# A change to a kernel

A Trainium2 kernel in Tile. Each change is traced through the code before it is run; then its result is given, and at the end why.

## The inputs

From the reference program:

~~~python
kernel_name = 'mk_adj_preln_d2_adj_512_a450c2'
def setup_inputs(seed: int = 0):
    np.random.seed(seed)
    _w = jnp.asarray
    def _rec_inputs():
        import jax
        import jax.numpy as jnp
        _gk = jax.random.key(seed)
        x = -0.0002928 + 1 * jax.random.normal(jax.random.fold_in(_gk, 1), (128, 128, 512), jnp.float32)
        _a = jax.random.bernoulli(jax.random.fold_in(_gk, 2), 0.03125, (128, 128, 128))
        _a = jnp.logical_or(_a, jnp.swapaxes(_a, -1, -2))
        _a = jnp.logical_or(_a, jnp.eye(128, dtype=bool))
        _af = _a.astype(jnp.float32)
        _af = _af * jax.random.uniform(jax.random.fold_in(_gk, 3), (128, 128, 128), jnp.float32, 0.05, 1)
        adj = _af
        _nm = jnp.ones((128, 128), dtype=bool)
        nodemask = jnp.where(_nm, 1.0, 0.0).astype(jnp.float32)
        return x, adj, nodemask
    x, adj, nodemask = _rec_inputs()
    def _L0_gnn_setup():
        import jax, jax.numpy as jnp
        import numpy as np
        B, N, DIN, DOUT, K = (4, 2048, 512, 512, 3)
        key = jax.random.key(seed)
        ks = jax.random.split(key, 8)
        X = jax.random.normal(ks[0], (B, N, DIN), dtype=jnp.float32)
        A = jax.random.uniform(ks[1], (B, N, N), dtype=jnp.float32)
        Wv = jax.random.normal(ks[2], (DIN, DOUT), dtype=jnp.float32) * 0.02
        bv = jax.random.normal(ks[3], (DOUT,), dtype=jnp.float32) * 0.02
        aw = jax.random.normal(ks[4], (2 * DOUT, 1), dtype=jnp.float32) * 0.05
        ab = jax.random.normal(ks[5], (1,), dtype=jnp.float32) * 0.05
        Wk = jax.random.normal(ks[6], (K, DIN, DOUT), dtype=jnp.float32) * 0.02
        bk = jax.random.normal(ks[7], (K, DOUT), dtype=jnp.float32) * 0.02
        return {'X': X, 'A': A, 'Wv': Wv, 'bv': bv, 'aw': aw, 'ab': ab, 'Wk': Wk, 'bk': bk}
    _L0_gnn_all = _L0_gnn_setup()
    _L0_gnn_in = {k: v for k, v in _L0_gnn_all.items() if k in ('Wv', 'bv', 'aw', 'ab', 'Wk', 'bk', )}
    del _L0_gnn_all
    def _L1_gnn_setup():
        import jax, jax.numpy as jnp
        import numpy as np
        B, N, IN_DIM, ATT_DIM = (2, 8192, 512, 512)
        key = jax.random.key(seed)
        k1, k2, k3, k4 = jax.random.split(key, 4)
        X = jax.random.normal(k1, (B, N, IN_DIM), dtype=jnp.float32)
        adj = jax.random.uniform(k2, (B, N, N), dtype=jnp.float32)
        mask = jnp.ones((B, N), dtype=jnp.float32)
        Wqk = jax.random.normal(k3, (IN_DIM, 2 * ATT_DIM), dtype=jnp.float32) / np.sqrt(IN_DIM)
        Wv = jax.random.normal(k4, (IN_DIM, IN_DIM), dtype=jnp.float32) / np.sqrt(IN_DIM)
        return {'X': X, 'adj': adj, 'mask': mask, 'Wqk': Wqk, 'Wv': Wv}
    _L1_gnn_all = _L1_gnn_setup()
    _L1_gnn_in = {k: v for k, v in _L1_gnn_all.items() if k in ('Wqk', 'Wv', )}
    del _L1_gnn_all
    return {
        "x": x,
        "adj": adj,
        "nodemask": nodemask,
        "L0_gnn_Wv": _L0_gnn_in["Wv"],
        "L0_gnn_bv": _L0_gnn_in["bv"],
        "L0_gnn_aw": _L0_gnn_in["aw"],
        "L0_gnn_ab": _L0_gnn_in["ab"],
        "L0_gnn_Wk": _L0_gnn_in["Wk"],
        "L0_gnn_bk": _L0_gnn_in["bk"],
        "L1_gnn_Wqk": _L1_gnn_in["Wqk"],
        "L1_gnn_Wv": _L1_gnn_in["Wv"],
    }
~~~

## The kernel

This version passes the check below.

~~~python
from contextlib import ExitStack
import concourse.bass as bass
import concourse.tile as tile
from concourse import mybir
from concourse.masks import make_identity
from concourse._compat import with_exitstack
FP = mybir.dt.float32
AF = mybir.ActivationFunctionType
OP = mybir.AluOpType
AX = mybir.AxisListType
@with_exitstack
def kernel_body(
    ctx: ExitStack,
    tc: tile.TileContext,
    x: bass.AP,
    adj: bass.AP,
    nodemask: bass.AP,
    wv0: bass.AP,
    bv0: bass.AP,
    aw: bass.AP,
    ab: bass.AP,
    wk: bass.AP,
    bk: bass.AP,
    wqk: bass.AP,
    wv1: bass.AP,
    out: bass.AP,
):
    nc = tc.nc
    B, N, D = x.shape
    K = wk.shape[0]
    P = 128
    DC = D // P
    HC = DC // 2
    HD = D // 2
    G = 2
    S32 = 32
    Q = P // S32
    NP = B // G
    EPS = 1e-5
    assert N == P and B <= P and B % G == 0 and D == 4 * P and K == 3
    const = ctx.enter_context(tc.tile_pool(name="const", bufs=1))
    loads = ctx.enter_context(tc.tile_pool(name="loads", bufs=3))
    front = ctx.enter_context(tc.tile_pool(name="front", bufs=2))
    small = ctx.enter_context(tc.tile_pool(name="small", bufs=3))
    ps_m = ctx.enter_context(tc.tile_pool(name="ps_m", bufs=4, space=bass.MemoryType.PSUM))
    ps_t = ctx.enter_context(tc.tile_pool(name="ps_t", bufs=4, space=bass.MemoryType.PSUM))
    setup_ctx = ExitStack()
    setup = setup_ctx.enter_context(tc.tile_pool(name="setup", bufs=1))
    late = {}
    def bcast(ap, offset, n):
        return bass.AP(tensor=ap.tensor, offset=ap.offset + offset, ap=[[0, P], [1, n]])
    xg, ag = {}, {}
    def load(p):
        s = slice(p * G, (p + 1) * G)
        xg[p] = loads.tile([P, G, D], FP, name="xg")
        nc.sync.dma_start(xg[p], x[s].rearrange("b n d -> n b d"))
        ag[p] = loads.tile([P, G, N], FP, name="ag")
        nc.sync.dma_start(ag[p], adj[s].rearrange("b n m -> n b m"))
    nc.scalar.preload_act_table_set("natural_log_exp_and_others")
    load(0)
    uctx = ExitStack()
    upool = uctx.enter_context(tc.tile_pool(name="upool", bufs=1))
    aw_bc = upool.tile([P, 2, D], FP, name="aw_bc")
    nc.sync.dma_start(aw_bc.rearrange("p a d -> p (a d)"), bcast(aw, 0, 2 * D))
    wv0_sb = upool.tile([P, DC, D], FP, name="wv0_sb")
    nc.sync.dma_start(wv0_sb, wv0.rearrange("(c p) o -> p c o", p=P))
    bv_bc = upool.tile([P, D], FP, name="bv_bc")
    nc.sync.dma_start(bv_bc, bcast(bv0, 0, D))
    ab_bc = setup.tile([P, 1], FP, name="ab_bc")
    nc.sync.dma_start(ab_bc, bcast(ab, 0, 1))
    nm = setup.tile([B, N], FP, name="nm")
    nc.sync.dma_start(nm, nodemask)
    def block0(pool, name, kh, nh):
        t = pool.tile([P, K, HC, HD], FP, name=name)
        for k in range(K):
            src = wk[k, kh * HD:(kh + 1) * HD, nh * HD:(nh + 1) * HD]
            nc.sync.dma_start(t[:, k], src.rearrange("(c p) o -> p c o", p=P))
        return t
    b11 = block0(const, "b11", 0, 0)
    b12 = block0(setup, "b12", 0, 1)
    b22 = block0(const, "b22", 1, 1)
    b21 = block0(const, "b21", 1, 0)
    bk_bc = []
    for k in range(K):
        bk_bc.append(setup.tile([P, D], FP, name=f"bk{k}_bc"))
        nc.sync.dma_start(bk_bc[k], bcast(bk, k * D, D))
    load(1)
    e = {}
    for kh in range(2):
        for nh in range(2):
            pool = setup if (kh, nh) == (0, 1) else const
            e[kh, nh] = pool.tile([P, HC, 2, HD], FP, name=f"e{kh}{nh}")
            src = wv1[kh * HD:(kh + 1) * HD, nh * HD:(nh + 1) * HD]
            nc.sync.dma_start(e[kh, nh][:, :, 1, :], src.rearrange("(c p) o -> p c o", p=P))
    ident = const.tile([P, P], FP, name="ident")
    make_identity(nc, ident)
    eps = const.tile([P, 1], FP, name="eps")
    nc.vector.memset(eps, EPS)
    def spread(dst, col):
        nc.tensor.transpose(dst, col.to_broadcast([P, P]), ident)
    u_bc = const.tile([P, 2, D], FP, name="u_bc")
    ucol = setup.tile([P, 2, DC], FP, name="ucol")
    ccol = setup.tile([P, 2], FP, name="ccol")
    for a in range(2):
        for c in range(DC):
            junk = front.tile([P, D], FP, name="junk", bufs=1)
            nc.vector.scalar_tensor_tensor(junk, wv0_sb[:, c, :], 1.0, aw_bc[:, a, :],
                                           op0=OP.mult, op1=OP.mult, accum_out=ucol[:, a, c:c + 1])
        pu = ps_t.tile([P, DC, P], FP, name="pt")
        for c in range(DC):
            spread(pu[:, c, :], ucol[:, a, c:c + 1])
        nc.vector.tensor_copy(u_bc[:, a, :], pu.rearrange("p c i -> p (c i)"))
        junk = front.tile([P, D], FP, name="junk", bufs=1)
        nc.vector.scalar_tensor_tensor(junk, bv_bc, 1.0, aw_bc[:, a, :],
                                       op0=OP.mult, op1=OP.mult, accum_out=ccol[:, a:a + 1])
    cz = const.tile([P, 1], FP, name="cz")
    nc.vector.tensor_scalar(cz, ccol[:, 0:1], ccol[:, 1:2], ab_bc, op0=OP.add, op1=OP.add)
    maskT = const.tile([P, B], FP, name="maskT")
    wscale = const.tile([P, B], FP, name="wscale")
    pm = ps_t.tile([P, DC, P], FP, name="pt")
    nc.tensor.transpose(pm[:, 0, :B], nm, ident[:B, :B])
    nc.vector.tensor_copy(maskT, pm[:, 0, :B])
    nc.vector.tensor_scalar(wscale, maskT, float(D) ** -0.5, None, op0=OP.mult)
    def combine(b11, b12, b21, b22, name, shape):
        t = [const.tile([P] + shape, FP, name=f"{name}{i}") for i in range(1, 5)]
        nc.vector.tensor_sub(t[0], b12, b11)
        nc.vector.tensor_sub(t[1], b22, t[0])
        nc.vector.tensor_sub(t[2], b22, b12)
        nc.vector.tensor_sub(t[3], b21, t[1])
        return dict(zip((5, 6, 7, 4, 1, 2, 3), t + [b11, b21, b22]))
    right0 = combine(b11, b12, b21, b22, "t", [K, HC, HD])
    bsum = const.tile([P, D], FP, name="bsum")
    nc.vector.tensor_add(bsum, bk_bc[0], bk_bc[1])
    nc.vector.tensor_add(bsum, bsum, bk_bc[2])
    uctx.close()
    wpool = setup_ctx.enter_context(tc.tile_pool(name="wpool", bufs=2))
    right1 = {}
    def score_matrix():
        pm = [ps_m.tile([P, D], FP, name="pm") for _ in range(DC)]
        for o in range(DC):
            wt = []
            for a in range(2):
                w = wpool.tile([P, DC, P], FP, name=f"w{a}")
                at = a * D + o * P
                nc.sync.dma_start(w, wqk[:, at:at + P].rearrange("(c p) o -> p c o", p=P))
                p = ps_t.tile([P, DC, P], FP, name="pt")
                for c in range(DC):
                    nc.tensor.transpose(p[:, c, :], w[:, c, :], ident)
                t = wpool.tile([P, D], FP, name=f"wt{a}")
                (nc.vector.tensor_copy if a else nc.scalar.copy)(t, p.rearrange("p c i -> p (c i)"))
                wt.append(t)
            for c in range(DC):
                nc.tensor.matmul(pm[c], wt[0][:, c * P:(c + 1) * P], wt[1],
                                 start=(o == 0), stop=(o == DC - 1))
        for c in range(DC):
            for nh in range(2):
                nc.scalar.copy(e[c // HC, nh][:, c % HC, 0, :], pm[c][:, nh * HD:(nh + 1) * HD])
        right1.update(combine(e[0, 0], e[0, 1], e[1, 0], e[1, 1], "f", [HC, 2, HD]))
    def norm_relu(src, name, pool):
        mv = small.tile([P, G, 2], FP, name="mv")
        for j in range(G):
            st = small.tile([P, 6], FP, name="st")
            nc.vector.bn_stats(st, src[:, j, :])
            nc.vector.bn_aggr(mv[:, j, :], st)
        mean, var = mv[:, :, 0], mv[:, :, 1]
        r = small.tile([P, 6, G], FP, name="r")
        nc.scalar.activation(r[:, 0], var, AF.Ln, bias=eps)
        nc.scalar.activation(r[:, 1], r[:, 0], AF.Exp, scale=-0.5)
        nc.vector.tensor_mul(r[:, 2], r[:, 1], r[:, 1])
        nc.vector.scalar_tensor_tensor(r[:, 3], var, EPS, r[:, 2], op0=OP.add, op1=OP.mult)
        nc.vector.tensor_scalar(r[:, 4], r[:, 3], -0.5, 1.5, op0=OP.mult, op1=OP.add)
        rs = small.tile([P, 2, G], FP, name="rs")
        nc.vector.tensor_mul(rs[:, 0], r[:, 1], r[:, 4])
        nc.vector.scalar_tensor_tensor(rs[:, 1], mean, -1.0, rs[:, 0], op0=OP.mult, op1=OP.mult)
        h = pool.tile([P, G, D], FP, name=name)
        for j in range(G):
            nc.scalar.activation(h[:, j, :], src[:, j, :], AF.Relu,
                                 bias=rs[:, 1, j:j + 1], scale=rs[:, 0, j:j + 1])
        return h
    H, S, X, SX, AT, T, TT, X1, H2, X2, SX2 = ({} for _ in range(11))
    def norm0(p):
        if p + 1 < NP and p + 1 not in xg:
            load(p + 1)
        h = H[p] = norm_relu(xg[p], "h", front)
        s = S[p] = small.tile([P, G, 2], FP, name="s")
        for j in range(G):
            for a in range(2):
                junk = front.tile([P, D], FP, name="junk", bufs=1)
                nc.vector.scalar_tensor_tensor(junk, h[:, j, :], 1.0, u_bc[:, a, :], op0=OP.mult,
                                               op1=OP.mult, accum_out=s[:, j, a:a + 1])
    def transposed(h, dst):
        hv = front.tile([P, G, D], FP, name="hv", bufs=1)
        for j in range(G):
            nc.vector.transpose(hv[:, j, :], h[:, j, :])
        v = hv.rearrange("p g (c f b) -> p f (g c) b", f=Q, b=S32)
        for n in range(Q):
            for f in range(Q):
                nc.sync.dma_start(dst[f * S32:(f + 1) * S32, :, n * S32:(n + 1) * S32],
                                  v[n * S32:(n + 1) * S32, f])
    def attention(p):
        a, s = ag.pop(p), S.pop(p)
        pz = ps_t.tile([P, DC, P], FP, name="pt")
        for j in range(G):
            spread(pz[:, j, :], s[:, j, 0:1])
        z = front.tile([P, G, N], FP, name="z")
        for j in range(G):
            nc.vector.tensor_scalar(z[:, j, :], pz[:, j, :], s[:, j, 1:2], cz, op0=OP.add, op1=OP.add)
        nc.vector.scalar_tensor_tensor(z, z, 0.2, z, op0=OP.mult, op1=OP.max)
        ex = front.tile([P, G, N], FP, name="ex")
        nc.scalar.activation(ex, z, AF.Exp)
        d = small.tile([P, 2, G], FP, name="d")
        for j in range(G):
            nc.vector.scalar_tensor_tensor(ex[:, j, :], ex[:, j, :], 1.0, a[:, j, :], op0=OP.mult,
                                           op1=OP.mult, accum_out=d[:, 0, j:j + 1])
        nc.vector.tensor_scalar(d[:, 0], d[:, 0], 1e-12, None, op0=OP.add)
        nc.vector.reciprocal(d[:, 1], d[:, 0])
        t = T[p] = front.tile([P, G, N], FP, name="t")
        for j in range(G):
            nc.vector.tensor_scalar(t[:, j, :], ex[:, j, :], d[:, 1, j:j + 1], None, op0=OP.mult)
        pa = ps_t.tile([P, DC, P], FP, name="pt")
        for j in range(G):
            nc.tensor.transpose(pa[:, j, :], a[:, j, :], ident)
        AT[p] = front.tile([P, G, N], FP, name="aT", bufs=3)
        for j in range(G):
            b = p * G + j
            nc.scalar.activation(AT[p][:, j, :], pa[:, j, :], AF.Copy, scale=maskT[:, b:b + 1])
    def t_transposed(p):
        t, tt = T.pop(p), front.tile([P, G, 2, N], FP, name="tt")
        pt = ps_t.tile([P, DC, P], FP, name="pt")
        for j in range(G):
            nc.tensor.transpose(pt[:, j, :], t[:, j, :], ident)
        nc.scalar.copy(tt[:, :, 0, :], pt[:, :G, :])
        pt = ps_t.tile([P, DC, P], FP, name="pt")
        for j in range(G):
            nc.tensor.matmul(pt[:, j, :], t[:, j, :], tt[:, j, 0, :], start=True, stop=True)
        nc.scalar.copy(tt[:, :, 1, :], pt[:, :G, :])
        TT[p] = tt
    def propagate(p):
        h, tt = H.pop(p), TT.pop(p)
        for j in range(G):
            for kh in range(2):
                pt = ps_t.tile([P, HC, 2, N], FP, name="pt")
                for c in range(HC):
                    at = (kh * HC + c) * P
                    nc.tensor.matmul(pt[:, c].rearrange("p k n -> p (k n)"), h[:, j, at:at + P],
                                     tt[:, j].rearrange("p k n -> p (k n)"), start=True, stop=True)
                nc.scalar.copy(X[p][:, 1:3, j, kh].rearrange("p k c n -> p c k n"), pt)
    def left_sums(a, pool, name, width):
        s = pool.tile([P, 4] + width, FP, name=name, bufs=1)
        nc.vector.tensor_add(s[:, 0], a[1, 0], a[1, 1])
        nc.vector.tensor_sub(s[:, 1], s[:, 0], a[0, 0])
        nc.vector.tensor_sub(s[:, 2], a[0, 0], a[1, 0])
        nc.vector.tensor_sub(s[:, 3], a[0, 1], s[:, 1])
        return dict(zip((5, 6, 7, 3, 1, 2, 4),
                        [s[:, 0], s[:, 1], s[:, 2], s[:, 3], a[0, 0], a[0, 1], a[1, 1]]))
    def products(left, right):
        def product(bank, i, first):
            _, n, m = left[i].shape
            chunks = [(k, c) for k in range(n) for c in range(m // P)]
            for at, (k, c) in enumerate(chunks):
                r = right[i][:, k, c]
                nc.tensor.matmul(bank[:, :r.shape[-1]], left[i][:, k, c * P:(c + 1) * P], r,
                                 start=(first and at == 0), stop=(at == len(chunks) - 1),
                                 skip_group_check=True)
        return product
    def prepare0(p):
        a = {(j, kh): X[p][:, :, j, kh].rearrange("p k c n -> p k (c n)")
             for j in range(G) for kh in range(2)}
        SX[p] = left_sums(a, front, "sx", [K, HD])
    def strassen0(p, steps):
        product = products(SX.pop(p), right0)
        X.pop(p)
        lo, hi = bsum[:, :HD], bsum[:, HD:]
        hb = X1[p] = front.tile([P, G, D], FP, name="x1", bufs=3)
        s = front.tile([P, 4, HD], FP, name="s0", bufs=1)
        ba, bb, bc = (ps_m.tile([P, D], FP, name="pm") for _ in range(3))
        a, b, c = ba[:, :HD], bb[:, :HD], bc[:, :HD]
        product(ba, 1, True)
        nc.vector.tensor_add(s[:, 0], a, hi)
        nc.vector.tensor_add(s[:, 1], a, lo)
        product(bb, 6, True)
        nc.vector.tensor_add(s[:, 2], b, s[:, 1])
        steps[0]()
        product(bc, 7, True)
        product(bb, 5, False)
        nc.vector.tensor_add(s[:, 3], b, s[:, 0])
        nc.vector.tensor_add(hb[:, 1, HD:], c, s[:, 3])
        steps[1]()
        product(ba, 2, False)
        nc.vector.tensor_add(hb[:, 0, :HD], a, lo)
        product(bb, 3, False)
        nc.vector.tensor_add(hb[:, 0, HD:], b, s[:, 0])
        product(bc, 4, False)
        nc.vector.tensor_add(hb[:, 1, :HD], c, s[:, 2])
        xs = xg.pop(p)
        for j in range(G):
            nc.vector.scalar_tensor_tensor(hb[:, j, :], hb[:, j, :], 0.0, xs[:, j, :],
                                           op0=OP.max, op1=OP.add)
    def strassen1(p):
        product = products(SX2.pop(p), R1)
        X2.pop(p)
        yv = late["p"].tile([P, G, 2, 2, HD], FP, name="yv")
        o = [[yv[:, j, nh].rearrange("p k d -> p (k d)") for nh in range(2)] for j in range(G)]
        s = late["p"].tile([P, 3, D], FP, name="s1")
        a, b, c = (ps_m.tile([P, D], FP, name="pm") for _ in range(3))
        product(a, 1, True)
        nc.scalar.copy(s[:, 0], a)
        product(b, 6, True)
        nc.vector.tensor_add(s[:, 1], b, s[:, 0])
        product(c, 7, True)
        product(b, 5, False)
        nc.vector.tensor_add(s[:, 2], b, s[:, 0])
        nc.vector.tensor_add(o[1][1], c, s[:, 2])
        product(a, 2, False)
        nc.scalar.copy(o[0][0], a)
        product(b, 3, False)
        nc.vector.tensor_add(o[0][1], b, s[:, 0])
        product(c, 4, False)
        nc.vector.tensor_add(o[1][0], c, s[:, 1])
        return yv
    def aggregate(p, yv):
        h2, at = H2.pop(p), AT.pop(p)
        w = small.tile([P, 6, G], FP, name="w")
        for j in range(G):
            pa = ps_t.tile([P, D], FP, name="pt")
            nc.tensor.matmul(pa, at[:, j, :], h2[:, j, :], start=True, stop=True)
            junk = front.tile([P, D], FP, name="junk", bufs=1)
            b = p * G + j
            nc.vector.scalar_tensor_tensor(
                junk.rearrange("p (k d) -> p k d", k=2), pa.rearrange("p (k d) -> p k d", k=2),
                wscale[:, b:b + 1], yv[:, j, :, 0, :], op0=OP.mult, op1=OP.mult,
                accum_out=w[:, 0, j:j + 1])
        return w
    def finish(p, yv, w):
        pw = ps_t.tile([P, DC, P], FP, name="pt")
        for j in range(G):
            spread(pw[:, j, :], w[:, 0, j:j + 1])
        nc.vector.tensor_reduce(w[:, 1], pw[:, :G, :], AX.X, OP.max, negate=True)
        for j in range(G):
            ej = front.tile([P, N], FP, name="ej")
            nc.scalar.activation(ej, pw[:, j, :], AF.Exp, bias=w[:, 1, j:j + 1],
                                 accum_out=w[:, 2, j:j + 1])
        nc.vector.tensor_add(w[:, 3], w[:, 0], w[:, 1])
        nc.scalar.activation(w[:, 4], w[:, 3], AF.Exp)
        nc.vector.reciprocal(w[:, 5], w[:, 2])
        nc.vector.tensor_mul(w[:, 3], w[:, 4], w[:, 5])
        x1 = X1.pop(p)
        for j in range(G):
            o = x1[:, j, :].rearrange("p (k d) -> p k d", k=2)
            nc.vector.scalar_tensor_tensor(o, yv[:, j, :, 1, :], w[:, 3, j:j + 1], o,
                                           op0=OP.mult, op1=OP.add)
        nc.sync.dma_start(out[p * G:(p + 1) * G].rearrange("b n d -> n b d"), x1)
    def begin(p):
        X[p] = front.tile([P, K, G, 2, HC, N], FP, name="x")
        transposed(H[p], X[p][:, 0].rearrange("p j h c n -> p (j h c) n"))
    nothing = (lambda: None, lambda: None)
    norm0(0)
    begin(0)
    attention(0)
    t_transposed(0)
    propagate(0)
    prepare0(0)
    norm0(1)
    R1 = None
    W = {}
    for p in range(NP + 1):
        if p < NP:
            if p + 1 < NP:
                n = p + 1
                steps = (lambda: (begin(n), attention(n)), lambda: t_transposed(n))
            else:
                steps = nothing
            strassen0(p, steps)
            if p + 1 < NP:
                propagate(p + 1)
        if p == 0:
            score_matrix()
            setup_ctx.close()
            R1 = {i: t.rearrange("p (s c) k o -> p s c (k o)", s=1) for i, t in right1.items()}
            late["p"] = ctx.enter_context(tc.tile_pool(name="late", bufs=1))
        if p < NP:
            H2[p] = norm_relu(X1[p], "h2", late["p"])
        if p > 0:
            yv = strassen1(p - 1)
            w = aggregate(p - 1, yv)
        if p + 1 < NP:
            prepare0(p + 1)
        if p > 0:
            finish(p - 1, yv, w)
        if p < NP:
            X2[p] = late["p"].tile([P, G, 2, HC, N], FP, name="x2")
            transposed(H2[p], X2[p].rearrange("p j h c n -> p (j h c) n"))
            a = {(j, kh): X2[p][:, j, kh:kh + 1].rearrange("p k c n -> p k (c n)")
                 for j in range(G) for kh in range(2)}
            SX2[p] = left_sums(a, late["p"], "sx2", [1, HD])
        if p + 2 < NP:
            norm0(p + 2)
_INS = ['x', 'adj', 'nodemask', 'L0_gnn_Wv', 'L0_gnn_bv', 'L0_gnn_aw', 'L0_gnn_ab', 'L0_gnn_Wk',
        'L0_gnn_bk', 'L1_gnn_Wqk', 'L1_gnn_Wv']
def kernel(**inputs):
    import numpy as _np
    import concourse.bacc as _bacc
    import concourse.tile as _tile
    from concourse import mybir as _mybir
    from concourse.bass_utils import run_bass_kernel_spmd as _run
    nc = _bacc.Bacc("TRN2", target_bir_lowering=False, num_devices=1)
    arrays, args = {}, []
    for name in _INS:
        a = _np.ascontiguousarray(inputs[name])
        arrays[f"in_{name}_dram"] = a
        args.append(nc.dram_tensor(f"in_{name}_dram", a.shape, _mybir.dt.from_np(a.dtype), kind="ExternalInput").ap())
    args.append(nc.dram_tensor("out_0_dram", inputs['x'].shape, _mybir.dt.float32, kind="ExternalOutput").ap())
    with _tile.TileContext(nc) as tc:
        kernel_body(tc, *args)
    r = _run(nc, [arrays], core_ids=[0])
    return r.results[0]["out_0_dram"]
~~~

## The check

Each version is built for the chip and then run in the instruction-level simulator with its race detector on. The run must end, and the outputs must be finite and agree with the reference within bounds. A version can fail by a data race, a semaphore race, a deadlock, NaN or inf, wrong values, a read of memory that it has not written, or a refusal by the build. The simulator fills memory that was never written with NaN and refuses most reads of bytes that still belong to an earlier tile. Tile gives a tile its slot at its first write; tiles of one tag take their slots in the order in which the code first writes them, while other ready work may be reordered; a deadlock over slots is found when the kernel is built.

## Change 1, to the kernel above

~~~diff
--- before.py
+++ after.py
@@ -70,9 +70,15 @@
     nc.sync.dma_start(ab_bc, bcast(ab, 0, 1))
     nm = setup.tile([B, N], FP, name="nm")
     nc.sync.dma_start(nm, nodemask)
+    def rows(dst, w, kh):
+        for c in range(DC):
+            at = c * P + kh * HC * S32
+            nc.sync.dma_start(dst[c * S32:(c + 1) * S32],
+                              w[at:at + HC * S32].rearrange("(f a) o -> a f o", a=S32))
     def block0(pool, name, kh, nh):
         t = pool.tile([P, K, HC, HD], FP, name=name)
-        for k in range(K):
+        rows(t[:, 0], wk[0, :, nh * HD:(nh + 1) * HD], kh)
+        for k in range(1, K):
             src = wk[k, kh * HD:(kh + 1) * HD, nh * HD:(nh + 1) * HD]
             nc.sync.dma_start(t[:, k], src.rearrange("(c p) o -> p c o", p=P))
         return t
@@ -90,8 +96,7 @@
         for nh in range(2):
             pool = setup if (kh, nh) == (0, 1) else const
             e[kh, nh] = pool.tile([P, HC, 2, HD], FP, name=f"e{kh}{nh}")
-            src = wv1[kh * HD:(kh + 1) * HD, nh * HD:(nh + 1) * HD]
-            nc.sync.dma_start(e[kh, nh][:, :, 1, :], src.rearrange("(c p) o -> p c o", p=P))
+            rows(e[kh, nh][:, :, 1, :], wv1[:, nh * HD:(nh + 1) * HD], kh)
     ident = const.tile([P, P], FP, name="ident")
     make_identity(nc, ident)
     eps = const.tile([P, 1], FP, name="eps")
@@ -147,7 +152,11 @@
                 for c in range(DC):
                     nc.tensor.transpose(p[:, c, :], w[:, c, :], ident)
                 t = wpool.tile([P, D], FP, name=f"wt{a}")
-                (nc.vector.tensor_copy if a else nc.scalar.copy)(t, p.rearrange("p c i -> p (c i)"))
+                if a:
+                    nc.vector.tensor_copy(t, p.rearrange("p c i -> p (c i)"))
+                else:
+                    nc.scalar.copy(t.rearrange("p (f c a) -> p f c a", f=Q, c=DC),
+                                   p.rearrange("p c (f a) -> p f c a", f=Q))
                 wt.append(t)
             for c in range(DC):
                 nc.tensor.matmul(pm[c], wt[0][:, c * P:(c + 1) * P], wt[1],
@@ -189,14 +198,14 @@
                 nc.vector.scalar_tensor_tensor(junk, h[:, j, :], 1.0, u_bc[:, a, :], op0=OP.mult,
                                                op1=OP.mult, accum_out=s[:, j, a:a + 1])
     def transposed(h, dst):
-        hv = front.tile([P, G, D], FP, name="hv", bufs=1)
-        for j in range(G):
-            nc.vector.transpose(hv[:, j, :], h[:, j, :])
-        v = hv.rearrange("p g (c f b) -> p f (g c) b", f=Q, b=S32)
+        hv = front.tile([P, Q, G, P], FP, name="hv", bufs=1)
         for n in range(Q):
-            for f in range(Q):
-                nc.sync.dma_start(dst[f * S32:(f + 1) * S32, :, n * S32:(n + 1) * S32],
-                                  v[n * S32:(n + 1) * S32, f])
+            for c in range(DC):
+                nc.sync.dma_start(hv[c * S32:(c + 1) * S32, n],
+                                  h[n * S32:(n + 1) * S32, :, c * P:(c + 1) * P])
+        for j in range(G):
+            nc.vector.transpose(dst[:, j].rearrange("p f (n b) -> p f n b", n=Q),
+                                hv[:, :, j].rearrange("p n (f a) -> p f n a", f=Q))
     def attention(p):
         a, s = ag.pop(p), S.pop(p)
         pz = ps_t.tile([P, DC, P], FP, name="pt")
@@ -352,8 +361,7 @@
         nc.sync.dma_start(out[p * G:(p + 1) * G].rearrange("b n d -> n b d"), x1)
     def begin(p):
         X[p] = front.tile([P, K, G, 2, HC, N], FP, name="x")
-        transposed(H[p], X[p][:, 0].rearrange("p j h c n -> p (j h c) n"))
-    nothing = (lambda: None, lambda: None)
+        transposed(H[p], X[p][:, 0].rearrange("p j h c n -> p j (h c) n"))
     norm0(0)
     begin(0)
     attention(0)
@@ -362,14 +370,17 @@
     prepare0(0)
     norm0(1)
     R1 = None
-    W = {}
+    ends = []
+    def end():
+        while ends:
+            finish(*ends.pop())
     for p in range(NP + 1):
         if p < NP:
             if p + 1 < NP:
                 n = p + 1
-                steps = (lambda: (begin(n), attention(n)), lambda: t_transposed(n))
+                steps = (lambda: (begin(n), attention(n), end()), lambda: t_transposed(n))
             else:
-                steps = nothing
+                steps = (end, lambda: None)
             strassen0(p, steps)
             if p + 1 < NP:
                 propagate(p + 1)
@@ -386,15 +397,16 @@
         if p + 1 < NP:
             prepare0(p + 1)
         if p > 0:
-            finish(p - 1, yv, w)
+            ends.append((p - 1, yv, w))
         if p < NP:
             X2[p] = late["p"].tile([P, G, 2, HC, N], FP, name="x2")
-            transposed(H2[p], X2[p].rearrange("p j h c n -> p (j h c) n"))
+            transposed(H2[p], X2[p].rearrange("p j h c n -> p j (h c) n"))
             a = {(j, kh): X2[p][:, j, kh:kh + 1].rearrange("p k c n -> p k (c n)")
                  for j in range(G) for kh in range(2)}
             SX2[p] = left_sums(a, late["p"], "sx2", [1, HD])
         if p + 2 < NP:
             norm0(p + 2)
+    end()
 _INS = ['x', 'adj', 'nodemask', 'L0_gnn_Wv', 'L0_gnn_bv', 'L0_gnn_aw', 'L0_gnn_ab', 'L0_gnn_Wk',
         'L0_gnn_bk', 'L1_gnn_Wqk', 'L1_gnn_Wv']
 def kernel(**inputs):
~~~

### Trace

Step 1. The hunks, in order.
- `rows` is new: four DMAs, each filling 32 partitions of a destination from strided rows of a DRAM matrix.
- `block0` uses `rows` for k = 0 only; k = 1, 2 keep the old row order.
- `e[kh, nh][:, :, 1, :]` is filled by `rows` from `wv1`.
- `score_matrix`: the copy for a = 0 permutes columns of `wt0`, PSUM tag `pt` to SBUF, on the Scalar engine.
- `transposed`: tag `hv` becomes [P, Q, G, P]; 16 DMAs come first, then two Vector transposes into `dst`.
- `begin` and the X2 call pass a 4-D `dst`; `nothing` and `W` go.
- `finish` is deferred through the list `ends` and `end()`: in `steps[0]`, and once after the loop. Touched tags: `yv`, `s1` (late, 1 buffer), `x1` (3), `w` (small, 3), `pt` (4), `ej` (2).

Step 2. Which feature lands where in `transposed`? The DMA gives `hv[c*32+i, n, j, q] = h[n*32+i, j, c*128+q]`. With q = f*32+a, the transpose works on 32×32 blocks (f, n): `dst[c*32+a, j, f, n*32+b] = h[n*32+b, j, c*128+f*32+a]`. First block c=0, f=0: features 0..31 on partitions 0..31. Middle, c=2, f=1: features 288..319 on partitions 64..95 of chunk 1. Last, c=3, f=3: features 480..511 on partitions 96..127 of chunk 3. All 16 (n, c) pairs write `hv`, so no byte of it is unwritten. Its size is 4·2·128 = 1024 floats, equal to the old G·D.

Step 3. Is the transpose legal in this form? Both operands are [128, 4, 4, 32] in SBUF, fp32, partition from dim 0; the output strides are 128, 32, 1 and the input strides 32, 256, 1. The Trainium skill describes the Vector transpose as independent 32×32 blocks, and each block here is one innermost run of 32. Whether the builder takes the extra dims is not shown by the printed lines; nothing in the shapes disagrees.

Step 4. Do the weights follow the same order? In `rows`, `at = c * P + kh * HC * S32` is c*128 + kh*64, and "(f a) o -> a f o" puts row c*128 + kh*64 + f'*32 + a at partition c*32+a, chunk f'. With f = 2*kh + f', this is c*128 + f*32 + a, the same map as step 2. For c=3, kh=1: at = 448, rows 448..511, in bounds. The destination slice is [32, 2, 256] and so is the source.

Step 5. Does mixing orders over k hurt Strassen? `left_sums` and `combine` add blocks of equal k only, and `product` contracts chunk (k, c) of left with chunk (k, c) of right. For k = 0 both sides use the new map; for k = 1, 2 `propagate` takes `at = (kh * HC + c) * P` and `block0` loads natural rows. Each k has its own consistent split of the contraction, so the sums agree.

Step 6. Do the rows of the score matrix match as well? The copy writes `wt0[f*128 + c*32 + a]` from transposed column c*128 + f*32 + a. Then `pm[c]` uses `wt[0][:, c * P:(c + 1) * P]`, so row c'*32+a of bank f is feature c'*128+f*32+a, and it goes to `e[f // HC, nh][:, f % HC, 0, :]`. That is the order of `wv1` and of X2. `wt1` is unpermuted, so output columns stay natural, as `aggregate` needs against `pa`. The source is PSUM read by the Scalar engine, three free dims, legal.

Step 7. Does the deferral hold in early trips? NP = 64. At p = 1 the tail appends (0, yv, w). At p = 2, `strassen0(2, steps)` runs `steps[0]`, whose `end()` calls `finish(0, ...)`; then `strassen1(1)` asks for a new `yv`. The single `yv` slot is free once finish(0) has read it. `x1`: tiles 0, 1 and 2 are live together at most, and it has 3 buffers; `hb` of trip 2 is first written after `steps[0]`. A middle trip, p = 30: finish(28) inside strassen0(30), then strassen1(29). This order holds.

Step 8. What of trip p = 63? `steps = (end, lambda: None)`, so `strassen0(63, steps)` calls finish(61). Then strassen1(62) writes `yv` of 62, and (62, yv, w) is appended.

Step 9. Trip p = 64: `if p < NP` is false, so neither `strassen0` nor any `end()` runs. `strassen1(63)` asks for `yv` with the slot still held by 62, whose last readers are in finish(62), not yet issued. `aggregate(63)` follows, and (63, yv, w) is appended. The list is now [62, 63]. After the loop, `end()` runs `finish(*ends.pop())`; `pop()` takes the last item, so finish(63) is written before finish(62).

Step 10. Can the scheduler run finish(62) early, to free `yv`? Its ops on w of 62 are ready, and reordering of ready work is allowed. But it begins with `pw = ps_t.tile([P, DC, P], FP, name="pt")`, first written by `spread`. Tiles of one tag are first written in code order, and the `pt` order here is pa, pa of aggregate(63), pw of finish(63), pw of finish(62). The two pa matmuls need only `at` and `h2`, so they can go. The pw of 63 cannot: `spread(pw[:, j, :], w[:, 0, j:j + 1])` reads w of 63, which comes from `accum_out=w[:, 0, j:j + 1]` of an op reading `yv[:, j, :, 0, :]` of 63.

Step 11. The cycle closes. yv(63) waits for the release of yv(62). That waits for finish(62)'s update, which reads `yv[:, j, :, 1, :]` of 62 scaled by `w[:, 3, j:j + 1]`, itself derived from pw(62). pw(62) waits its turn behind pw(63), and pw(63) needs w(63), which needs yv(63). The four `pt` buffers do not help, as the first-write order binds and not the count. `late` has `bufs=1` and `yv` has no override.

Step 12. Weighing. The permutation of weights, score matrix and transposes is consistent, and the deferral is sound up to p = 63. In the drain after the loop, the last-in order of `ends.pop()` against the single `yv` slot makes a circular wait on every schedule. It is a cycle over slots, so the forecast is that it is found when the kernel is built, before any values exist. The remaining doubt is a builder refusal over the 4-D transpose, which is less likely.

Verdict before the run: it deadlocks (chance of passing: 4 in 100).

### Result

The version deadlocked.

~~~text
DeadlockException: Deadlock detected!
Tile yv_16641 (needed by I-16657, InstTensorTensor from kernel.py::322) is waiting for a slot of tag 'yv' (without tag= or offset=, a tile's tag is its name) of pool 'late' (bufs=1); all of that tag's slots are held by yv_16581.
If the tiles on a line above must be live at the same time, raise bufs= for their tag or give some of them another tag.
  line 425, in kernel: with _tile.TileContext(nc) as tc:
~~~

## Trying a fix

Steps 9 to 11 found it: likely yv_16641 is trip 63's tile and yv_16581 is trip 62's, in the single 'yv' slot of pool 'late' (bufs=1). A repair must write `finish` of 62 before `strassen1(63)`; one `end()` there also removes the last-in order.

~~~diff
--- before.py
+++ after.py
@@ -393,4 +393,5 @@
             H2[p] = norm_relu(X1[p], "h2", late["p"])
         if p > 0:
+            end()
             yv = strassen1(p - 1)
             w = aggregate(p - 1, yv)
~~~

In trips 1 to 63 the list is already empty at the new call, so nothing moves. In trip 64 `finish` of 62 takes its `pt` tile before the `pa` and `pw` tiles of 63 and frees `yv`; the final call then handles 63 alone. No buffer is added. The remaining risk is values or a build refusal in the new transpose, which the deadlock hid; its index maps agree, so this weighs little. Chance of passing: 90 in 100.

The patched version passed the check.

The run confirms that the added `end()` breaks the slot cycle and that no fault behind it fails the check; the patched version was not run on a chip. It cures the fault and keeps the deferral, giving up only the freedom to write `finish` of 62 later. "A repair must write `finish` of 62 before `strassen1(63)`" is too strong: a second `yv` buffer, if it fits, would break the cycle too. The numbers in "trip 63's tile" and "trip 62's" count the value passed to `strassen1`, not the loop's `p`: those tiles are asked for in trips 64 and 63.

## Why change 1 failed

The deciding rule, that tiles of one tag are first written in the order of the code, is given with the check. Other ready work may move past a waiting instruction, but a first write may not overtake an earlier one of its tag. Before the change, `finish(p - 1, yv, w)` was written in the trip that wrote `yv`, so each drain stood ahead of the next `strassen1` in the code, trip 64 included.

On a chip. The build stops while the instructions are being ordered, so no program exists and nothing reaches a chip.

The trace in hindsight. Steps 9 to 11 decided it. The trip numbers (finish(0) at 2, finish(28) at 30, finish(61) at 63) recount correctly.

Step 1 is false in listing `s1` among the "Touched tags" of the deferral: `finish` does not use `s1`. Step 10 is false in "Its ops on w of 62 are ready": only column 0 of `w` is ready, which `spread` reads into `pw`; the other ops depend on `pw`.

The builder doubt in step 3 about the 4-D transpose was a guess. The patched version keeps that transpose and the permuted weights, and its pass settles both for the build and the simulator.

To carry over. When a consumer is deferred by a trip through a list, check the last trip for a tile whose next first write needs a slot that the consumer still holds. Writing the drain before that first write is the plain way out. If the drain is written later, none of the first writes that it needs may stand, within its tag, behind one that depends on the waiting tile.
